# A change to a kernel

A Trainium2 kernel in raw Bass. Each change is traced through the code before it is run; then its result is given, and at the end why.

## The inputs

The reference program's inputs, by name, type and shape:

~~~text
L0_attn_x: float32 [16, 256, 128]
L0_attn_w_qkv: float32 [128, 384]
L0_attn_b_qkv: float32 [384]
L0_attn_w_out: float32 [128, 128]
L0_attn_b_out: float32 [128]
L0_attn_w1_rpe: float32 [1, 32]
L0_attn_b1_rpe: float32 [32]
L0_attn_w2_rpe: float32 [32, 16]
L0_attn_b2_rpe: float32 [16]
L0_ffn_router_weight: float32 [8, 128]
L0_ffn_router_bias: float32 [8]
L0_ffn_gate_up_proj: float32 [8, 128, 512]
L0_ffn_gate_up_bias: float32 [8, 512]
L0_ffn_down_proj: float32 [8, 256, 128]
L0_ffn_down_bias: float32 [8, 128]
L1_attn_qk_w: float32 [128, 256]
L1_attn_qk_b: float32 [256]
L1_attn_v_w: float32 [128, 128]
L1_attn_cproj_w: float32 [128, 128]
L1_attn_resid_gain: float32 [1, 16, 1, 1]
L1_attn_skip_gain: float32 [1, 16, 1, 1]
L1_attn_centre_gain: float32 [1, 16, 1, 1]
L1_ffn_W: float32 [128, 128]
L1_ffn_b: float32 [128]
L1_ffn_V_r: float32 [128, 32]
L1_ffn_C: float32 [128, 32]
~~~

## The kernel

This version passes the check below. Parts that the changes do not touch are left out, as marked.

~~~python
from contextlib import ExitStack
import concourse.bass as bass
from concourse import mybir
ALU = mybir.AluOpType
ACT = mybir.ActivationFunctionType
F32 = mybir.dt.float32
BF16 = mybir.dt.bfloat16
U32 = mybir.dt.uint32
I32 = mybir.dt.int32
AX = mybir.AxisListType
P = 128
B, T, D = 16, 256, 128
H, HD = 16, 8
Q4 = 4
NT = B * T // P
E, I = 8, 256
TOPK = 2
G = 8
# ... lines 19 to 25 left out
EPS = 1e-5
QSCALE = float(HD) ** -0.5
NEG = -1.0e30
PARTS = 3
# ... lines 30 to 33 left out
MROW = 96
REL = 512
TAB = 384
C_EYE, C_MA, C_MB = 0, P, 2 * P
# ... lines 38 to 48 left out
class Step:
# ... lines 50 to 57 left out
    def buf(self, d=0):
        return (self.k + d) % self.period
class Shared:
    pass
def build(nc, x_in, w_qkv, b_qkv, w_out, b_out, w1_rpe, b1_rpe, w2_rpe, b2_rpe, router_w, router_b,
          gu_w, gu_b, down_w, down_b, qk_w, qk_b, v_w, cproj_w, resid, skip, centre, f_w, f_b, f_v, f_c,
          consts, rel, out):
    with ExitStack() as ctx:
        def sb(name, shape, dt=F32):
            return ctx.enter_context(nc.sbuf_tensor(name, shape, dt))
        def sem(name):
            return ctx.enter_context(nc.semaphore(name))
        v = Shared()
        v.sem = sem
# ... lines 72 to 76 left out
        v.ps = ctx.enter_context(nc.psum_tensor("ps", [P, 8, 512], F32))
        v.x = sb("x", [P, NT, D])
        v.rows = sb("rows", [P, NT, D + 2])
        v.gate = v.rows[:, :, 0:D]
        v.xnT = sb("xnT", [P, NT * P])
        v.probs = sb("probs", [P, 8, 1024])
        v.qs = sb("qs", [P, 3, H, T], BF16)
        v.ks = sb("ks", [P, 3, H, T], BF16)
# ... lines 85 to 87 left out
        v.nothing = sb("nothing", [P, 2 * H])
# ... lines 89 to 91 left out
        v.cst = sb("cst", [P, C_ALL])
        v.eyeb = sb("eyeb", [P, P], BF16)
        v.maskA = sb("maskA", [P, P], BF16)
        v.maskB = sb("maskB", [P, P], BF16)
        v.wqk0 = sb("wqk0", [P, 2, P])
# ... lines 97 to 102 left out
        v.bo = sb("bo", [P, D])
        v.onesT = sb("onesT", [P, T])
        v.cols = sb("cols", [P, 8])
        v.rwT = sb("rwT", [P, E])
# ... lines 107 to 118 left out
        v.mx = sb("mx", [P, 3, 2, H])
# ... lines 120 to 127 left out
        v.stat = sb("stat", [P, 4, NT])
# ... lines 129 to 135 left out
        v.mv = v.probs[:, 6, 6 * NT:8 * NT].rearrange("p (k t n) -> p k t n", k=4, n=2)
# ... lines 137 to 145 left out
        first = attention(nc, v, 0, setup(nc, v))
# ... lines 147 to 153 left out
def setup(nc, v):
    sem = v.sem
    ps, cst, x, gate, xnT = v.ps, v.cst, v.x, v.gate, v.xnT
    at = [0]
# ... lines 158 to 193 left out
    router_mm, router_cp = sem("su_router_mm"), sem("su_router_cp")
# ... lines 195 to 197 left out
    ln, rs, shift, norm = sem("su_ln"), sem("su_rs"), sem("su_shift"), sem("su_norm")
# ... lines 199 to 204 left out
    def small_weights(dve):
        dve.wait_ge(small_mm, 1)
        nc.vector.tensor_scalar(v.cols[:, 0:1], ps[:, 2, 0:1], QSCALE, None, ALU.mult).then_inc(small_cp, 1)
        nc.vector.tensor_copy(v.cols[:, 1:3], ps[:, 2, 1:3]).then_inc(small_cp, 1)
        nc.vector.tensor_scalar(v.cols[:, 3:4], ps[:, 2, 3:4], QSCALE, None, ALU.mult).then_inc(small_cp, 1)
# ... lines 210 to 213 left out
        nc.vector.tensor_copy(bvb, v.cols[:, 2:3].broadcast_to([P, P])).then_inc(small_cp, 1)
    def small_results(dve):
        dve.wait_ge(small_mm, 2)
        nc.vector.tensor_copy(v.bo[:], ps[:, 3, 0:P]).then_inc(small_cp, 1)
# ... lines 218 to 220 left out
        nc.vector.tensor_scalar(v.gub[:, 2:4, :], rows_e[:, 2:4], 1.0, None, ALU.add).then_inc(small_cp, 1)
    def routing(dve, meanwhile):
        L, cand, one1, L2, one2, both, ew = (rt[:, k] for k in range(7))
        m1, m2, rk, gap = (small[:, NT * k:NT * k + NT] for k in range(4))
        cnt, tiles, ends = (small[:, 4 * NT + E * k:4 * NT + E * k + E] for k in range(3))
        rank = cst[:, C_RANK:C_RANK + E].unsqueeze(1).broadcast_to([P, NT, E])
        steps = [0]
        def step(ins):
            ins.then_inc(ro, 1)
# ... lines 230 to 239 left out
        dve.wait_ge(lg, G)
# ... lines 241 to 245 left out
        nc.vector.tensor_tensor(both, one1, one2, ALU.add).then_inc(chosen, 1)
        nc.vector.tensor_tensor(ew, L, wide(m1), ALU.subtract).then_inc(chosen, 1)
        nc.vector.tensor_tensor(gap, m2, m1, ALU.subtract).then_inc(chosen, 1)
# ... lines 249 to 265 left out
        for k, hot in enumerate((one1, one2)):
# ... lines 267 to 269 left out
            step(nc.vector.tensor_scalar(v.rowid[:, k, :], cst[:, C_ROWS:C_SPARE], float(k * B * T), None, ALU.add))
        own = one1.rearrange("p t e -> p (t e)")[0:1, 0:SLOT_TILES]
        step(nc.vector.tensor_scalar(own, cst[0:1, C_TILES + NT:C_ROWS], ends[0:1, 0:1], None, ALU.is_ge))
        for e in range(1, E - 1):
            step(nc.vector.scalar_tensor_tensor(own, cst[0:1, C_TILES + NT:C_ROWS], ends[0:1, e:e + 1], own,
                                                ALU.is_ge, ALU.add))
        step(nc.vector.tensor_copy(v.owner[:], own))
        dve.wait_ge(ex, 2)
        step(nc.vector.tensor_reduce(m2, ew, AX.X, ALU.add))
        step(nc.vector.reciprocal(v.wt[:, 0, :], m2))
        step(nc.vector.tensor_tensor(v.wt[:, 1, :], v.wt[:, 0, :], gap, ALU.mult))
        assert steps[0] == ROUTED
    def sync(sp):
# ... lines 283 to 285 left out
        sp.dma_start(cst[:, :], v.consts[:, :]).then_inc(c_load, 16)
# ... lines 287 to 320 left out
        sp.dma_start(v.slots_in[:, :].rearrange("(t p) d -> p t d", p=P),
                     zero.unsqueeze(1).broadcast_to([P, SLOT_TILES, D + 2])).then_inc(slots_zero, 16)
# ... lines 323 to 326 left out
        for i, src in enumerate((v.bias_r, v.bias_f)):
# ... lines 328 to 336 left out
    def gpsimd(pool, rests):
        for buf in range(3):
            nc.gpsimd.memset(v.qs[:, buf].bitcast(F32), 0.0).then_inc(zeroed, 1)
            nc.gpsimd.memset(v.ks[:, buf].bitcast(F32), 0.0).then_inc(zeroed, 1)
        nc.gpsimd.memset(v.vpad[:], 0.0).then_inc(zeroed, 1)
        nc.gpsimd.memset(v.nothing[:], 0.0).then_inc(zeroed, 1)
        pool.wait_ge(zeroed, 8)
        nc.gpsimd.memset(v.vpad[:].rearrange("p b c (i w) -> p (b c i) w", w=32)[:, :, HD:2 * HD], 1.0
                         ).then_inc(zeroed, 1)
        pool.wait_ge(zeroed, 9)
        nc.gpsimd.memset(v.ks[MROW:P].rearrange("p b h t -> p (b h t)").bitcast(F32), PAIR_OF_MINUS_ONES).then_inc(zeroed, 1)
        pool.wait_ge(zeroed, 10)
        rests()
        pool.wait_ge(slots_zero, 16)
        pool.wait_ge(ro, ROUTED)
    def vector(dve):
        nc.vector.memset(v.eps[:], EPS).then_inc(ln, 1)
# ... lines 354 to 359 left out
        layernorm_moments(nc, dve, v, ln, x_load, 0)
        layernorm_shift(nc, dve, v, rs, shift, 0)
        layernorm_moments(nc, dve, v, ln, x_load, 1)
        dve.wait_ge(r_load, 16 * R_LOADS)
        nc.vector.tensor_scalar(hid[0:RPE, :], relb, rpc[:, 0:1], rpc[:, 1:2], ALU.mult, ALU.add).then_inc(hidden, 1)
        layernorm_shift(nc, dve, v, rs, shift, 1)
# ... lines 366 to 369 left out
        layernorm_moments(nc, dve, v, ln, x_load, 2)
        dve.wait_ge(c_load, 16 * 3)
        nc.vector.tensor_copy(v.eyeb[:], eye).then_inc(copied, 1)
        nc.vector.tensor_copy(v.maskA[:], cst[:, C_MA:C_MA + P]).then_inc(copied, 1)
        layernorm_shift(nc, dve, v, rs, shift, 2)
        layernorm_moments(nc, dve, v, ln, x_load, 3)
        nc.vector.tensor_copy(v.maskB[:], cst[:, C_MB:C_MB + P]).then_inc(copied, 1)
        nc.vector.tensor_copy(flipb, flip).then_inc(copied, 1)
        layernorm_shift(nc, dve, v, rs, shift, 3)
# ... lines 379 to 382 left out
        for src, dst in ((wqkv, v.wqk0), (wqk, v.wqk1)):
# ... lines 384 to 391 left out
        nc.vector.tensor_copy(rowsp[:, 5, :].rearrange("p (h d) -> p h d", d=HD),
                              gains[0:1, 1, :].unsqueeze(2).broadcast_to([1, H, HD])).then_inc(copied, 1)
        nc.vector.tensor_scalar(rowsp[:, 6, :].rearrange("p (h d) -> p h d", d=HD),
                                gains[0:1, 2, :].unsqueeze(2).broadcast_to([1, H, HD]), -1.0, None, ALU.mult
                                ).then_inc(copied, 1)
        nc.vector.tensor_copy(v.wv0[:], wqkv[:, 2 * P:3 * P]).then_inc(copied, 1)
        nc.vector.tensor_tensor(v.wvs[:].rearrange("p (h d) -> p h d", d=HD),
                                v.wv1[:].rearrange("p (h d) -> p h d", d=HD),
                                gains[:, 0, :].unsqueeze(2).broadcast_to([P, H, HD]), ALU.mult).then_inc(copied, 1)
        dve.wait_ge(eb_load, 48)
        for c in range(PARTS):
            nc.vector.tensor_copy(b3[:, c, :], blast).then_inc(eb_parts, 1)
            if c < PARTS - 1:
                dve.wait_ge(eb_parts, 2 * c + 2)
                nc.vector.tensor_tensor(blast, blast, b3[:, c, :], ALU.subtract).then_inc(eb_parts, 1)
                dve.wait_ge(eb_parts, 2 * c + 3)
# ... lines 408 to 423 stand in the diff
        parts_one()
        parts_two()
        for k in range(2 * NB):
            act.wait_ge(tab_mm, k + 1)
            n = k % NB
            nc.scalar.activation(tabs[k // NB][:, 512 * n:512 * n + 512], ps[:, 4 + k % 3, :], ACT.Copy).then_inc(tab_cp, 1)
# ... lines 430 to 435 left out
    def tensor(pe, projections):
# ... lines 437 to 442 left out
        def small_columns():
            pe.wait_ge(copied, 5 + 4 + 13)
            for k in range(7):
                nc.tensor.matmul(ps[:, 2, k:k + 1], rowsp[:, k, :], v.ones[0:1, 0:1], start=True, stop=True)
            nc.tensor.matmul(ps[0:RANK, 2, 128:256], fv, eye, start=True, stop=True)
            nc.tensor.matmul(ps[0:RANK, 2, 256:384], fc, eye, start=True, stop=True)
            pe.wait_ge(eb_load, 48)
# ... lines 450 to 456 stand in the diff
                    pe.wait_ge(trc, g - 1)
                pe.wait_ge(norm, 4 * g + 4)
                for c in range(4):
                    mm = nc.tensor.transpose(ps[:, 4 + g % 2, P * c:P * c + P], gate[:, 4 * g + c, :], eye)
# ... lines 461 to 466 stand in the diff
                mm.then_inc(lg, 1)
            if g == 2:
                pe.wait_ge(copied, 5)
                pe.wait_ge(hidden, 6)
                for k in range(2):
                    nc.tensor.matmul(ps[0:H, k, :], w2p, hid[:, REL * k:REL * k + REL], start=True, stop=True).then_inc(bias_mm, 1)
# ... lines 473 to 475 left out
        for k in range(2 * NB):
# ... lines 477 to 486 left out
            if k == 3:
                pe.wait_ge(chosen, 1)
                both = rt[:, 5].rearrange("p t e -> p (t e)")
                nc.tensor.matmul(ps[:, 0, 0:NT * E], cst[:, C_BEFORE:C_BEFORE + P], both, start=True, stop=True)
# ... lines 491 to 494 left out
def layernorm_moments(nc, dve, v, ln, x_load, k):
    dve.wait_ge(x_load[k // 2], 16)
    for c in range(8):
        nc.vector.bn_stats(v.bst[:, k, c, :], v.x[:, 8 * k + c, :]).then_inc(ln, 1)
    dve.wait_ge(ln, 1 + 16 * k + 8)
    for c in range(8):
        nc.vector.bn_aggr(v.mv[:, k, c, :], v.bst[:, k, c, :]).then_inc(ln, 1)
def layernorm_shift(nc, dve, v, rs, shift, k):
    r, m = v.stat[:, 2, 8 * k:8 * k + 8], v.stat[:, 3, 8 * k:8 * k + 8]
    dve.wait_ge(rs, k + 1)
    nc.vector.reciprocal(r, r).then_inc(shift, 1)
    dve.wait_ge(shift, 2 * k + 1)
    nc.vector.scalar_tensor_tensor(m, v.mv[:, k, :, 0], -1.0, r, ALU.mult, ALU.mult).then_inc(shift, 1)
def layernorm_root(nc, act, v, ln, rs, k):
    act.wait_ge(ln, 1 + 16 * (k + 1))
    nc.scalar.activation(v.stat[:, 2, 8 * k:8 * k + 8], v.mv[:, k, :, 1], ACT.Sqrt, bias=v.eps[:, 0:1]).then_inc(rs, 1)
def layernorm_apply(nc, act, v, shift, norm, g):
    act.wait_ge(shift, 2 * (g // 2 + 1))
    for t in range(4 * g, 4 * g + 4):
        nc.scalar.activation(v.gate[:, t, :], v.x[:, t, :], ACT.Identity, bias=v.stat[:, 3, t:t + 1],
                             scale=v.stat[:, 2, t:t + 1]).then_inc(norm, 1)
def pipeline(eng, body, first, loop, rounds, last, period, count, between=None):
    for k in range(first, loop):
# ... lines 518 to 525 left out
def experts(nc, v, before):
    sem = v.sem
    ps, cst, wgu, wdn, biases = v.ps, v.cst, v.wgu, v.wdn, v.biases
    eye = cst[:, C_EYE:C_EYE + P]
    at = [0]
    def take(n):
        at[0] += n
        return v.probs[:].rearrange("p a b -> p (a b)")[:, at[0] - n:at[0]]
# ... lines 534 to 559 left out
    def stored(eng, s, d):
        eng.wait_ge(y_store[s.buf(d) % 4], 16 * (2 * s.turn(d) + s.buf(d) // 4 + 1))
    def sync(sp):
        def body(s):
            if s.has(1):
                b = s.buf(1)
# ... lines 566 to 575 left out
    def tensor(pe):
        held = {}
        def body(s):
            if s.has(1):
                b = s.buf(1)
# ... lines 581 to 584 left out
            if s.has():
                b = s.buf() % 2
# ... lines 587 to 590 left out
                for c in range(4):
                    mm = nc.tensor.matmul(ps[:, b, P * c:P * c + P], stage[:, b, P * c:P * c + P], xgT[:, b, :],
                                          start=True, stop=True)
                mm.then_inc(gu_full, 1)
            if s.has(-2):
                e2 = owner(pe, nc.tensor, held, s, -2)
                b = s.buf(-2) % 2
# ... lines 598 to 610 left out
    def scalar(act):
        held = {}
        def body(s):
            if s.has(1):
                b = s.buf(1) % 2
# ... lines 616 to 619 left out
                nc.scalar.activation(xgT[:, b, :], ps[:, 2 + b, 0:P], ACT.Copy).then_inc(x_evac, 1)
                nc.scalar.activation(stage[:, b, :], wgu[:, bass.ds(e1, 1), :].rearrange("p a n -> p (a n)"), ACT.Copy
                                     ).then_inc(staged, 1)
            if s.has():
                b = s.buf() % 2
# ... lines 625 to 628 left out
            if s.has(-2):
                b = s.buf(-2)
# ... lines 631 to 634 left out
                nc.scalar.activation(yo[:, b % 4, :], ps[:, 4 + b % 2, 0:D], ACT.Copy, scale=share[:, b:b + 1]
# ... lines 636 to 639 left out
    def vector(dve):
        held = {}
        def body(s):
            if s.has():
                b = s.buf() % 2
# ... lines 645 to 649 left out
                for c in range(4):
                    dst = (gt if c < 2 else up)[:, b, P * (c % 2):P * (c % 2) + P]
                    nc.vector.tensor_scalar(dst, ps[:, b, P * c:P * c + P], v.gub[:, c, bass.ds(e, 1)],
                                            LIMIT if c < 2 else LIMIT + 1.0, ALU.add, ALU.min).then_inc(clipped, 1)
            if s.has(-1):
                b = s.buf(-1) % 2
# ... lines 656 to 659 left out
                nc.vector.scalar_tensor_tensor(ac[:, b, :], up[:, b, :], 1.0 - LIMIT, gl[:, b, :], ALU.max, ALU.mult
# ... lines 661 to 663 left out
                b = s.buf(-1)
                nc.vector.tensor_tensor(rows[:, b:b + 1], xg[:, b, D:D + 1], cst[:, C_SPARE + b:C_SPARE + b + 1], ALU.max
# ... lines 666 to 668 left out
    def gpsimd(pool):
        def body(s):
            if s.has(-3):
                pool.wait_ge(y_evac, s.n(-3) + 1)
                pool.wait_ge(row_done, s.n(-3) + 1)
            if s.has(-1):
                b = s.buf(-1)
                pool.wait_ge(x_full, s.n(-1) + 1)
                nc.gpsimd.tensor_tensor(share[:, b:b + 1], xg[:, b, D + 1:D + 2], v.nothing[:, 0:1], ALU.add
                                        ).then_inc(weighed, 1)
            if s.has(-3):
                b = s.buf(-3)
                nc.gpsimd.indirect_dma_start(v.mixed[:, :], bass.IndirectOffsetOnAxis(ap=rows[:, b:b + 1], axis=0),
                                             yo[:, b % 4, :], None).then_inc(y_store[b % 4], 16)
        before[1](pool)
        run(pool, body)
    return sync, gpsimd, vector, scalar, tensor
def middle(nc, v, before):
    sem = v.sem
    ps, gate, x, xnT, cst, stat = v.ps, v.gate, v.x, v.xnT, v.cst, v.stat
    eye = cst[:, C_EYE:C_EYE + P]
    fb = v.biases[:, E * P:BIASES * P]
    flat = v.probs[:].rearrange("p a b -> p (a b)")
    ys = flat[:, 0:4096].rearrange("p (g k n) -> p g k n", g=4, k=TOPK)
    bst = flat[:, 4096:4144].rearrange("p (g t k) -> p g t k", g=2, t=4)
    mv = flat[:, 4144:4176].rearrange("p (g t k) -> p g t k", g=4, t=4)
    got = [sem(f"mi_loaded{i}") for i in range(4)]
    cleared = sem("mi_stacks_cleared")
    mix, s1 = sem("mi_mix"), sem("mi_silu")
# ... lines 698 to 704 stand in the diff
        return a[:, 4 * g:4 * g + 4, :]
    def four(a):
        return a.rearrange("p (t d) -> p t d", d=D)
    def sync(sp):
        before[0](sp)
        for g in range(G):
            if g >= 4:
                sp.wait_ge(res, RES * (g - 4) + 1)
            for k in range(TOPK):
# ... lines 714 to 720 stand in the diff
        pool.wait_ge(halved, 1)
        def mixture(g):
# ... lines 723 to 759 stand in the diff
            for c in range(4):
# ... lines 761 to 788 stand in the diff
        def ffn_silu(g):
            act.wait_ge(fm, g + 1)
# ... lines 791 to 806 stand in the diff
        def turn(g):
            pe.wait_ge(nrm, 4 * (g + 1))
            if g >= 3:
                pe.wait_ge(trc, g - 2)
            for c in range(4):
                mm = nc.tensor.transpose(ps[:, g % 3, P * c:P * c + P], gate[:, 4 * g + c, :], eye)
            mm.then_inc(tr, 1)
        def product(g):
# ... lines 815 to 817 left out
            nc.tensor.matmul(ps[:, 3 + g % 4, :], v.onesb[:], fb.unsqueeze(1).broadcast_to([P, 4, D]),
                             start=True, stop=False, skip_group_check=True)
            for c in range(4):
                t = 4 * g + c
                o = ps[:, 3 + g % 4, D * c:D * c + D]
                mm = nc.tensor.matmul(o, xnT[:, P * t:P * t + P], v.feff[:], start=False, stop=True,
                                      skip_group_check=True)
            mm.then_inc(fm, 1)
        for g in range(G + 1):
            if g < G:
# ... lines 828 to 834 stand in the diff
    return sync, gpsimd, vector, scalar, tensor
class Units:
    def __init__(self, count, lead):
        self.count = count
        self.order = [("A", j) for j in range(lead)]
        for j in range(count - lead):
            self.order += [("B", j), ("A", j + lead)]
        self.order += [("B", j) for j in range(count - lead, count)]
    def exists(self, k, kind):
        return 0 <= (k if kind == "A" else k - 1) < B
    def slot(self, k, pos):
# ... lines 846 to 855 left out
def attention(nc, v, layer, ahead_of=None):
    U = Units(8, 4) if layer == 0 else Units(6, 3)
    NU = U.count
    ps, x, gate, xnT, probs, qs, ks = v.ps, v.x, v.gate, v.xnT, v.probs, v.qs, v.ks
    vpad, cols, xb, cum, ev, raw, rec = v.vpad, v.cols, v.xb, v.cum, v.ev, v.raw, v.rec
    qkf, qkr, qk3, mx, mres, m3, mT = v.qkf, v.qkr, v.qk3, v.mx, v.mres, v.m3, v.mT
    rden, on, yt, eyeb, maskA, maskB = v.rden, v.on, v.yt, v.eyeb, v.maskA, v.maskB
    wqk, wo = (v.wqk0, v.wo0) if layer == 0 else (v.wqk1, v.wo1)
    bq, bk = (0, 1) if layer == 0 else (3, 4)
    ring = ps[:, 0:6, :].rearrange("p (s b) n -> p s (b n)", s=3)
    od = ps[:, 6, :]
    misc = ps[:, 7, :]
    def sem(name):
        return v.sem(f"l{layer}_{name}")
    full = {"A": sem("a_full"), "B": sem("b_full")}
    used = {"A": sem("a_used"), "B": sem("b_used")}
    exp_done = sem("exp_done") if layer == 0 else used["B"]
    pv_done = sem("pv_done")
    if layer == 0:
        taken, biased = sem("b_taken"), sem("b_biased")
    qk_full, v_full = sem("qk_full"), sem("v_full")
# ... lines 877 to 879 left out
    s1_done, r1_done, s2_done, s3_done = sem("s1"), sem("r1"), sem("s2"), sem("s3")
# ... lines 881 to 891 left out
    else:
        e_full, e_evac, shaped = sem("e_full"), sem("e_evac"), sem("shaped")
        masked = sem("masked")
        fin_done = sem("fin")
        out_st = sem("out_st")
    STACK_DMAS = 2
    first = Step(-2, 0, 3, B)
# ... lines 899 to 909 left out
    MISC = ["QK", "V", "E", "Y", "M"] if layer else ["QK", "V", "Y", "M"]
# ... lines 911 to 915 left out
    def misc_free(eng, s, use):
        at = MISC.index(use)
        for back in range(0, -3, -1):
            for m in reversed(MISC[:at] if back == 0 else MISC):
# ... lines 920 to 922 left out
    def heads_of(kind, j):
        if layer == 0:
            return range(4 * (j // 2), 4 * (j // 2) + 4), j % 2, T
        if j < 4:
            return range(4 * j, 4 * j + 4), (1 if kind == "A" else 0), T
        return range(8 * (j - 4), 8 * (j - 4) + 8), (0 if kind == "A" else 1), P
    def apart(k):
        return ASIDE if k >= HELP else ()
    def freed(s, d, j):
        m, aside = s.n(d), apart(s.k + d)
        if not aside:
            return used["B"], NU * (m - 1) + j + 1
        if j in aside:
            return taken, len(aside) * (m - HELP) + aside.index(j) + 1
        before = sum(i not in aside for i in range(j))
        return used["B"], NU * (HELP - 1) + (NU - len(aside)) * (m - HELP) + before + 1
# ... lines 939 to 944 left out
    def sync(sp):
        def ahead(*counts):
            return [c if isinstance(c, int) else sp.snap(sp.to_reg(c)) for c in counts]
        def stacks(s):
            b = s.buf(1)
            stored, scored = ahead(16 * PART_DMAS * (s.n(1) + 1), NU * (s.n(-2) + 1))
# ... lines 951 to 956 stand in the diff
        def parts(s, c):
            b = s.buf(2)
            (done,) = ahead(s.n(2) + 1)
            sp.wait_ge((s1_done, s2_done, s3_done)[c], done)
            for a in range(2):
                sp.dma_start(v.parts_d[b, a, PART_ROWS[a][c]].rearrange("r p t -> p r t"),
                             qk3[:, a, c, :].unsqueeze(1).broadcast_to([P, PARTS - c, T])
# ... lines 964 to 988 left out
        def inverses_in(s):
            (written,) = ahead(16 * (s.n(INV) + 1))
            sp.wait_ge(rec_st, written)
            sp.dma_start(rden[:], v.rec_d[:, :].unsqueeze(1).broadcast_to([H, HD, T])).then_inc(rec_ld, 16)
        def maxima(s):
            b = s.buf()
            (turned,) = ahead(s.n() + 1)
            sp.wait_ge(mt_evac, turned)
            sp.dma_start(qs[MROW:MROW + PARTS, b].rearrange("c h (u p) -> c (h u) p", p=P), mT[:]
# ... lines 998 to 1027 left out
                    inverses_in(s)
                if s.has(2):
                    parts(s, 2)
                if s.has(-2):
                    sums_in(s)
                if s.has():
                    maxima(s)
# ... lines 1035 to 1042 stand in the diff
            sp.wait_ge(v.b_zero, 1)
            sp.dma_start(v.biases[0:PARTS, :], v.bias3_d[:].rearrange("c r n -> c (r n)")).then_inc(v.b_load, 16)
            sp.wait_ge(pv_done, NU * B)
            def division(k):
                if k == 6:
                    sums_in(last)
                    outputs_in(last)
# ... lines 1050 to 1055 left out
    def rest_one(eng, ops, s):
        eng.wait_ge(s1_done, s.n(2) + 1)
        ops.tensor_tensor(qkr[:], qkf[:], qk3[:, :, 0, :], ALU.subtract).then_inc(r1_done, 1)
    def rest_two(eng, ops, s):
        eng.wait_ge(s2_done, s.n(2) + 1)
        ops.tensor_tensor(qk3[:, :, 2, :], qkr[:], qk3[:, :, 1, :], ALU.subtract).then_inc(s3_done, 1)
    def parts_gpsimd(pool, s):
        m = mx[:, s.buf()].rearrange("p t h -> p h t")
        nothing = v.nothing[:].rearrange("p (h t) -> p h t", t=2)
        n = 4 * s.n()
        pool.wait_ge(used["A"], NU * (s.n() + 1))
        pool.wait_ge(mt_full, s.n(-1) + 1)
        nc.gpsimd.tensor_tensor(m3[:, 0], m, nothing, ALU.add).then_inc(max_parts, 1)
        pool.wait_ge(max_parts, n + 1)
        nc.gpsimd.tensor_tensor(mres[:], m, m3[:, 0], ALU.subtract).then_inc(max_parts, 1)
        pool.wait_ge(max_parts, n + 2)
        nc.gpsimd.tensor_tensor(m3[:, 1], mres[:], nothing, ALU.add).then_inc(max_parts, 1)
        pool.wait_ge(max_parts, n + 3)
        nc.gpsimd.tensor_tensor(m3[:, 2], mres[:], m3[:, 1], ALU.subtract).then_inc(max_parts, 1)
    def bias_aside(pool, s, n, j):
        heads, c, _ = heads_of("B", j)
# ... lines 1077 to 1079 left out
        nc.gpsimd.tensor_tensor(p, p, v.tabB[:, heads[0]:heads[0] + 4, off:off + T], ALU.add).then_inc(biased, 1)
    def gpsimd(pool):
        def rests():
            rest_one(pool, nc.gpsimd, first)
            rest_two(pool, nc.gpsimd, first)
        if layer == 0:
            ahead_of[1](pool, rests)
            for k in range(TOPK):
                if k:
                    pool.wait_ge(sorted_in, 16 * NT)
                nc.gpsimd.tensor_copy(v.rows[:, :, D:D + 1], v.rowid[:, k].unsqueeze(2)).then_inc(labelled, 1)
                nc.gpsimd.tensor_copy(v.rows[:, :, D + 1:D + 2], v.wt[:, k].unsqueeze(2)).then_inc(labelled, 1)
# ... lines 1092 to 1101 left out
        def scale(s):
# ... lines 1103 to 1106 left out
            nc.gpsimd.tensor_tensor(on[:], raw[:], rden[:], ALU.mult).then_inc(on_done, 1)
        def running_mean(s):
            pool.wait_ge(e_evac, 2 * (s.n(DIV) + 1))
            nc.gpsimd.tensor_tensor(cum[:], cum[:], v.share, ALU.mult).then_inc(shaped, 1)
            pool.wait_ge(shaped, 2 * s.n(DIV) + 1)
            nc.gpsimd.tensor_tensor(on[:], on[:], cum[:], ALU.add).then_inc(shaped, 1)
        def residual(s):
            y = yt[:].rearrange("p (c d) -> p c d", c=2)
            pool.wait_ge(y_evac, s.n(DIV) + 1)
            nc.gpsimd.tensor_tensor(y, x[:, bass.ds(s.n(DIV) * 2, 2), :], y, ALU.add).then_inc(fin_done, 1)
        def second_body(s):
            if s.has(DIV):
                scale(s)
            if s.has():
                tokens(s)
            if s.has(2):
                rest_one(pool, nc.gpsimd, s)
                rest_two(pool, nc.gpsimd, s)
            if s.has(DIV):
                running_mean(s)
            if s.has():
                parts_gpsimd(pool, s)
            if s.has(DIV):
                residual(s)
        def body(s):
            if s.has() and s.k >= HELP:
                tokens(s)
            if s.has(2) and (layer or s.k >= HELP):
                rest_one(pool, nc.gpsimd, s)
            for n, j in enumerate(apart(s.k)):
                if n == 1 and s.has(2):
                    rest_two(pool, nc.gpsimd, s)
                if n == 2 and s.has():
                    parts_gpsimd(pool, s)
                if s.has(-1):
                    bias_aside(pool, s, n, j)
# ... lines 1143 to 1156 stand in the diff
        def add_bias(s, j, slot):
            heads, c, _ = heads_of("B", j)
            off = P * (1 - c)
            dve.wait_ge(full["B"], NU * s.n(-1) + j + 1)
            if s.has(-2):
                dve.wait_ge(pv_done, NU * s.n(-2) + j + 1)
            nc.vector.tensor_tensor(probs[:, j, :].rearrange("p (h n) -> p h n", n=T),
                                    ring[:, slot].rearrange("p (h n) -> p h n", n=T),
                                    v.tabB[:, heads[0]:heads[0] + 4, off:off + T], ALU.add).then_inc(used["B"], 1)
# ... lines 1166 to 1168 left out
        def scale(s):
# ... lines 1170 to 1173 left out
            nc.vector.tensor_tensor(on[:], raw[:], rden[:], ALU.mult).then_inc(on_done, 1)
        def add_shape(s):
# ... lines 1176 to 1178 left out
            nc.vector.tensor_tensor_scan(cum[:], v.onesT[:], misc[:, 0:T], 0.0, ALU.mult, ALU.add).then_inc(e_evac, 1)
            dve.wait_ge(on_done, s.n(DIV) + 1)
            nc.vector.scalar_tensor_tensor(on[:], misc[:, 0:T], cols[:, 5:6], on[:], ALU.mult, ALU.add
                                           ).then_inc(e_evac, 1)
        def causal(s, j, slot):
            dve.wait_ge(full["B"], NU * s.n(-1) + j + 1)
            diagonal = ring[:, slot].rearrange("p (h n) -> p h n", n=T)[:, :, 0:P]
            nc.vector.tensor_tensor(diagonal, diagonal, maskB[:].unsqueeze(1).broadcast_to([P, 4, P]), ALU.add
                                    ).then_inc(masked, 1)
        def maximum_parts(s):
            m = mx[:, s.buf()].rearrange("p t h -> p h t")
            n = 4 * s.n()
            dve.wait_ge(used["A"], NU * (s.n() + 1))
# ... lines 1192 to 1195 left out
            nc.vector.tensor_tensor(mres[:], m, m3[:, 0], ALU.subtract).then_inc(max_parts, 1)
# ... lines 1197 to 1199 left out
            nc.vector.tensor_tensor(m3[:, 2], mres[:], m3[:, 1], ALU.subtract).then_inc(max_parts, 1)
        def project(s):
# ... lines 1202 to 1204 left out
            g = gate[:, bass.ds(s.n(DIV) * 2, 2), :]
            if layer == 0:
                if s.k == 3:
                    dve.wait_ge(sorted_in, 16 * TOPK * NT)
                nc.vector.tensor_tensor(g, o, v.bo[:].unsqueeze(1).broadcast_to([P, 2, D]), ALU.add).then_inc(y_evac, 1)
            else:
                if s.has(DIV - 1):
                    dve.wait_ge(out_st, 16 * (s.n(DIV - 1) + 1))
                nc.vector.tensor_tensor(y, o, g, ALU.mult).then_inc(y_evac, 1)
        def body(s):
            for pos, (kind, j) in enumerate(U.order):
                if pos == SCALE and s.has(DIV):
                    scale(s)
                if layer and pos == 8 and s.has(DIV):
                    add_shape(s)
                if U.exists(s.k, kind):
                    if kind == "A":
                        maximum(s, j, U.slot(s.k, pos))
                    elif layer == 0 and j not in apart(s.k):
                        add_bias(s, j, U.slot(s.k, pos))
                    elif layer and j < 4:
                        causal(s, j, U.slot(s.k, pos))
                if kind == "A" and j == NU - 1 and s.has() and (layer == 0 and s.k < HELP):
# ... lines 1228 to 1230 left out
                if layer == 0 and s.has(2):
                    if pos == 4 and s.k < HELP:
                        rest_one(dve, nc.vector, s)
                    if pos == 7 and s.k < HELP:
                        rest_two(dve, nc.vector, s)
                if pos == PROJECT and s.has(DIV):
                    project(s)
            if layer == 0 and s.k == B:
                dve.wait_ge(full["A"], NU * B)
                nc.vector.memset(v.biases.bitcast(F32), 0.0).then_inc(v.b_zero, 1)
        ahead_of[2](dve)
        emit(dve, body)
        if layer == 0:
            def division(k):
                if k == 0:
                    scale(last)
# ... lines 1247 to 1250 left out
                if k == 6:
                    scale(drained)
                    project(drained)
            late.vector = division
    def scalar(act):
        def parts_one(s):
# ... lines 1257 to 1259 left out
            nc.scalar.activation(qkf[:, 0], misc[:, 0:T], ACT.Identity, bias=cols[:, bq:bq + 1], scale=QSCALE
                                 ).then_inc(qk_evac, 1)
            nc.scalar.activation(qkf[:, 1], misc[:, T:2 * T], ACT.Identity, bias=cols[:, bk:bk + 1]
# ... lines 1263 to 1266 left out
            nc.scalar.activation(qk3[:, :, 0, :], qkf[:], ACT.Copy).then_inc(s1_done, 1)
        def parts_two(s):
            act.wait_ge(r1_done, s.n(2) + 1)
            nc.scalar.activation(qk3[:, :, 1, :], qkr[:], ACT.Copy).then_inc(s2_done, 1)
        def values(s):
            b = s.buf()
# ... lines 1273 to 1277 left out
            for c in range(2):
                nc.scalar.activation(dst[:, 4 * c:4 * c + 4, :, 0:HD],
                                           pv[:, c, :].rearrange("p (q i d) -> p q i d", q=4, i=4), ACT.Copy
                                     ).then_inc(v_evac, 1)
        def max_rows(s):
# ... lines 1283 to 1285 left out
            nc.scalar.activation(mT[:], misc[0:PARTS * 2 * H, 0:P // 2].bitcast(BF16), ACT.Copy).then_inc(mt_evac, 1)
        def exponential(s, j, slot):
# ... lines 1288 to 1293 left out
            else:
# ... lines 1295 to 1300 left out
                nc.scalar.activation(probs[:, j, :], ring[:, slot], ACT.Exp).then_inc(exp_done, 1)
        def take(s, j, slot):
# ... lines 1303 to 1305 left out
            nc.scalar.activation(probs[:, j, :], ring[:, slot], ACT.Copy).then_inc(taken, 1)
        def outputs(s):
# ... lines 1308 to 1310 left out
            nc.scalar.activation(ev[:].rearrange("p r t -> p (r t)"), od, ACT.Copy).then_inc(ev_done, 1)
# ... lines 1312 to 1315 left out
        def body(s):
            if layer == 0 and s.k < HELP and s.has():
                if s.has(-1):
                    act.wait_ge(v_full, s.n(-1) + 1)
                nc.scalar.activation(xb[:], xnT[:, bass.ds(s.n() * T, T)], ACT.Copy).then_inc(xb_done, 1)
            for pos, (kind, j) in enumerate(U.order):
# ... lines 1322 to 1325 left out
                if kind == "B" and U.exists(s.k, kind):
                    for what, i in (SEQ[j] if apart(s.k) else (("exp", j),)):
                        if what == "take":
                            take(s, i, U.slot(s.k, pos))
                        else:
                            exponential(s, i, U.slot(s.k, pos))
# ... lines 1332 to 1347 left out
        ahead_of[3](act, lambda: parts_one(first), lambda: parts_two(first))
        if layer:
            act.wait_ge(v.transposed, G)
# ... lines 1351 to 1353 left out
    def tensor(pe):
        def batch_tokens(s, d):
            return xnT[:, bass.ds(s.n(d) * T, T)]
        def slot_free(s, pos):
            former = U.before(s.k, pos)
            if former:
                kind, j, back = former
                if kind == "A":
                    pe.wait_ge(used["A"], NU * s.n(back) + j + 1)
                else:
                    pe.wait_ge(*freed(s, back, j))
        def first_pass(s, pos, j):
            b, o = s.buf(), ring[:, U.slot(s.k, pos)]
            heads, t, w = heads_of("A", j)
# ... lines 1368 to 1370 left out
            for n, h in enumerate(heads):
                last = n == len(heads) - 1
                q = qs[0:MROW, b, h, P * t:P * t + P]
                at = o[:, w * n:w * n + w]
                if layer == 0:
                    if n % 2 == 0:
                        off = P * (1 - t)
                        nc.tensor.matmul(o[:, T * n:T * n + 2 * T], eyeb[:], v.tabA[:, h:h + 2, off:off + T],
                                         start=True, stop=False, skip_group_check=True)
                    mm = nc.tensor.matmul(at, q, ks[0:MROW, b, h, :], start=False, stop=True, skip_group_check=True)
                elif w == T:
                    if n % 2 == 0:
                        diagonal = o[:, T * n:T * n + 2 * T].rearrange("p (h t) -> p h t", t=T)[:, :, P:T]
                        nc.tensor.matmul(diagonal, eyeb[:], maskA[:].unsqueeze(1).broadcast_to([P, 2, P]),
                                         start=True, stop=False, skip_group_check=True)
                    mm = nc.tensor.matmul(at, q, ks[0:MROW, b, h, :], start=False, stop=True, skip_group_check=True)
                else:
                    if n % 4 == 0:
                        nc.tensor.matmul(o[:, P * n:P * n + 4 * P], eyeb[:], maskA[:].unsqueeze(1).broadcast_to([P, 4, P]),
                                         start=True, stop=False, skip_group_check=True)
                    mm = nc.tensor.matmul(at, q, ks[0:MROW, b, h, 0:P], start=False, stop=True, skip_group_check=True)
                if last:
                    mm.then_inc(full["A"], 1)
        def second_pass(s, pos, j):
            b, o = s.buf(-1), ring[:, U.slot(s.k, pos)]
            heads, c, w = heads_of("B", j)
            if j == 0:
                pe.wait_ge(max_ld, 16 * (s.n(-1) + 1))
            slot_free(s, pos)
            for n, h in enumerate(heads):
                k = ks[0:MROW + PARTS, b, h, P * c:P * c + P]
                at = o[:, w * n:w * n + w]
                if w == T:
                    mm = nc.tensor.matmul(at, k, qs[0:MROW + PARTS, b, h, :], start=(n % 2 == 0), stop=True, skip_group_check=True)
                else:
                    if n % 4 == 0:
                        nc.tensor.matmul(o[:, P * n:P * n + 4 * P], eyeb[:], maskB[:].unsqueeze(1).broadcast_to([P, 4, P]),
                                         start=True, stop=False, skip_group_check=True)
                    mm = nc.tensor.matmul(at, k, qs[0:MROW + PARTS, b, h, P:T], start=False, stop=True, skip_group_check=True)
                if n == len(heads) - 1:
                    mm.then_inc(full["B"], 1)
        def values(s, d, j):
            b = s.buf(d)
            heads, c, w = heads_of("B", j)
# ... lines 1415 to 1420 left out
            for n, h in enumerate(heads):
                i, q = h // 4, h % 4
                at = 32 * i - 16 * (i // 2)
                mm = nc.tensor.matmul(od[32 * q:32 * q + 32, T * (i % 2) + t0:T * (i % 2) + T],
                                      vpad[:, b, 4 * c + q, at:at + 32], probs[:, j, w * n:w * n + w],
                                      start=(j == 0 and i == 0), stop=(j == NU - 1), skip_group_check=True)
            mm.then_inc(pv_done, 1)
        def projections(s):
            misc_free(pe, s, "QK")
            for a in range(2):
                mm = nc.tensor.matmul(misc[:, T * a:T * a + T], wqk[:, a, :], batch_tokens(s, 2), start=True, stop=True)
            mm.then_inc(qk_full, 1)
        def outputs(s):
# ... lines 1434 to 1438 left out
            for c in range(2):
                mm = nc.tensor.matmul(misc[:, D * c:D * c + D], on[:, P * c:P * c + P], wo[:], start=True, stop=True)
            mm.then_inc(y_full, 1)
        def turn_maxima(s):
            misc_free(pe, s, "M")
            pe.wait_ge(max_parts, 4 * (s.n() + 1))
            nc.tensor.transpose(misc[0:PARTS * 2 * H, 0:P // 2].bitcast(BF16),
                                m3[:].rearrange("p c h t -> p (c h t)"), eyeb[:]).then_inc(mt_full, 1)
        def body(s):
            for pos, (kind, j) in enumerate(U.order):
# ... lines 1449 to 1453 left out
                if pos == V and s.has():
# ... lines 1455 to 1457 left out
                    for c in range(2):
                        mm = nc.tensor.matmul(misc[:, P * c:P * c + P], xb[:, P * c:P * c + P], w,
                                              start=True, stop=True)
                    mm.then_inc(v_full, 1)
# ... lines 1462 to 1468 left out
                if U.exists(s.k, kind):
                    (first_pass if kind == "A" else second_pass)(s, pos, j)
# ... lines 1471 to 1475 left out
        ahead_of[4](pe, lambda: projections(first))
# ... lines 1477 to 1492 left out
def _constants():
# ... lines 1494 to 1499 left out
    c[:, C_MA:C_MA + P] = np.where(n <= p, 0.0, NEG)
    c[:, C_MB:C_MB + P] = np.where(n >= p, 0.0, NEG)
# ... lines 1502 to 1527 left out
    shape = inputs["L0_attn_x"].shape
# ... lines 1529 to 1532 left out
~~~

## The check

Each version is built for the chip and then run in the instruction-level simulator with its race detector on. The run must end, and the outputs must be finite and agree with the reference within bounds. A version can fail by a data race, a semaphore race, a deadlock, NaN or inf, wrong values, a read of memory that it has not written, or a refusal by the build. The simulator fills memory that was never written with NaN and refuses most reads of bytes that still belong to an earlier tile.

## Change 1, to the kernel above

~~~diff
--- before.py
+++ after.py
@@ -408,16 +408,18 @@
         small_weights(dve)
         routing(dve, small_results)
     def scalar(act, parts_one, parts_two):
-        act.wait_ge(router_mm, 1)
-        nc.scalar.activation(v.rwT[:], ps[:, 3, 0:E], ACT.Copy).then_inc(router_cp, 1)
         def transposed(groups):
             for g in groups:
                 act.wait_ge(tr, g + 1)
                 nc.scalar.activation(xnT[:, 512 * g:512 * g + 512], ps[:, 4 + g % 2, :], ACT.Copy).then_inc(trc, 1)
+        layernorm_root(nc, act, v, ln, rs, 0)
         for g in range(G):
-            if g % 2 == 0:
-                layernorm_root(nc, act, v, ln, rs, g // 2)
+            if g % 2 == 1 and g < G - 1:
+                layernorm_root(nc, act, v, ln, rs, g // 2 + 1)
             layernorm_apply(nc, act, v, shift, norm, g)
+            if g == 0:
+                act.wait_ge(router_mm, 1)
+                nc.scalar.activation(v.rwT[:], ps[:, 3, 0:E], ACT.Copy).then_inc(router_cp, 1)
             transposed(range(max(g - 1, 0), g))
         transposed(range(G - 1, G))
         act.wait_ge(small_cp, 7)
@@ -450,7 +452,6 @@
             nc.tensor.transpose(ps[:, 2, 384:384 + 4 * E], braw[0:4 * E, :], eye[0:4 * E, 0:4 * E]).then_inc(small_mm, 1)
         pe.wait_ge(c_load, 16 * 3)
         nc.tensor.transpose(ps[:, 3, 0:E], rw, eye[0:E, 0:E]).then_inc(router_mm, 1)
-        pe.wait_ge(router_cp, 1)
         for g in range(G + 1):
             if g < G:
                 if g >= 2:
@@ -461,6 +462,8 @@
                 mm.then_inc(tr, 1)
             if g >= 1:
                 pe.wait_ge(trc, g)
+                if g == 1:
+                    pe.wait_ge(router_cp, 1)
                 for t in range(4 * g - 4, 4 * g):
                     mm = nc.tensor.matmul(ps[:, 3, 2 * P + E * t:2 * P + E * t + E], xnT[:, P * t:P * t + P], v.rwT[:],
                                           start=(t == 0), stop=True, skip_group_check=True)
@@ -698,7 +701,7 @@
     scaled = sem("mi_scaled")
     res, nrm = sem("mi_residual"), sem("mi_normalise")
     fin = sem("mi_scale_and_shift")
-    RES = 9
+    RES = 11
     halved = sem("mi_exponent")
     tr, trc, fm, gd = sem("mi_tr"), sem("mi_trc"), sem("mi_ffn"), sem("mi_gate")
     def tiles(a, g):
@@ -714,7 +717,7 @@
                 first = SPARE + B * T * k + 4 * P * g
                 sp.dma_start(four(ys[:, g % 4, k]),
                              v.mixed[first:first + 4 * P, :].rearrange("(c p) d -> p c d", p=P)).then_inc(got[g % 4], 16)
-    def gpsimd(pool):
+    def gpsimd(pool, rest_one, rest_two):
         before[1](pool)
         minus_half = flat[:, 4176:4180]
         nc.gpsimd.memset(minus_half, -0.5).then_inc(halved, 1)
@@ -723,37 +726,36 @@
             y, z = ys[:, g % 4, 0], ys[:, g % 4, 1]
             pool.wait_ge(got[g % 4], 32 * (g // 4 + 1))
             nc.gpsimd.tensor_tensor(y, y, z, ALU.add).then_inc(mix, 1)
-        def gated(g):
-            z = four(ys[:, g % 4, 1])
-            pool.wait_ge(s1, g + 1)
-            nc.gpsimd.tensor_tensor(z, four(ys[:, g % 4, 0]), tiles(gate, g), ALU.mult).then_inc(scaled, 1)
         def scale_and_shift(g):
             r, m = stat[:, 2, 4 * g:4 * g + 4], stat[:, 3, 4 * g:4 * g + 4]
             pool.wait_ge(res, RES * (g + 1))
-            nc.gpsimd.tensor_scalar(r, mv[:, g % 4, 0:4, 1], EPS, None, ALU.add).then_inc(fin, 1)
-            pool.wait_ge(fin, 3 * g + 1)
-            nc.gpsimd.tensor_tensor(r, r, minus_half, ALU.pow).then_inc(fin, 1)
-            pool.wait_ge(fin, 3 * g + 2)
+            nc.gpsimd.tensor_tensor(r, mv[:, g % 4, 0:4, 1], minus_half, ALU.pow).then_inc(fin, 1)
+            pool.wait_ge(fin, 2 * g + 1)
             nc.gpsimd.tensor_tensor(m, mv[:, g % 4, 0:4, 0], r, ALU.mult).then_inc(fin, 1)
-        for g in range(G + 2):
+        for g in range(G + 1):
             if g < G:
                 mixture(g)
-            if 1 <= g <= G:
-                gated(g - 1)
-            if g >= 2:
-                scale_and_shift(g - 2)
-            if g in (5, 6):
-                nc.gpsimd.memset(v.qs[:, g - 4].bitcast(F32), 0.0).then_inc(cleared, 1)
+            if g >= 1:
+                scale_and_shift(g - 1)
+            if g in (3, 4):
+                nc.gpsimd.memset(v.qs[:, g - 2].bitcast(F32), 0.0).then_inc(cleared, 1)
+            if g == 5:
+                nc.gpsimd.memset(v.ks[:, 1].bitcast(F32), 0.0).then_inc(cleared, 1)
+            if g == 6:
+                rest_one()
             if g == 7:
-                nc.gpsimd.memset(v.ks[:, 1].bitcast(F32), 0.0).then_inc(cleared, 1)
+                rest_two()
         nc.gpsimd.tensor_scalar(v.share, v.share, v.cols[:, 6:7], None, ALU.mult).then_inc(cleared, 1)
         pool.wait_ge(cleared, 4)
         nc.gpsimd.memset(v.ks[MROW:P, 1].bitcast(F32), PAIR_OF_MINUS_ONES).then_inc(cleared, 1)
     def vector(dve):
         before[2](dve)
         def residual(g):
+            z = four(ys[:, g % 4, 0])
+            dve.wait_ge(s1, g + 1)
+            nc.vector.tensor_tensor(z, z, tiles(gate, g), ALU.mult).then_inc(scaled, 1)
             dve.wait_ge(scaled, g + 1)
-            nc.vector.tensor_tensor(tiles(x, g), tiles(x, g), four(ys[:, g % 4, 1]), ALU.add).then_inc(res, 1)
+            nc.vector.tensor_tensor(tiles(x, g), tiles(x, g), z, ALU.add).then_inc(res, 1)
         def moments(g):
             n = RES * g + 1
             dve.wait_ge(res, n)
@@ -761,28 +763,28 @@
                 nc.vector.bn_stats(bst[:, g % 2, c, :], x[:, 4 * g + c, :]).then_inc(res, 1)
             dve.wait_ge(res, n + 4)
             if g >= 4:
-                dve.wait_ge(fin, 3 * (g - 3))
+                dve.wait_ge(fin, 2 * (g - 3))
             for c in range(4):
                 nc.vector.bn_aggr(mv[:, g % 4, c, :], bst[:, g % 2, c, :]).then_inc(res, 1)
-        def normalise(g):
-            z = tiles(gate, g)
-            dve.wait_ge(fin, 3 * g + 3)
-            for c in range(4):
-                t = 4 * g + c
-                nc.vector.tensor_scalar(gate[:, t, :], x[:, t, :], stat[:, 2, t:t + 1], stat[:, 3, t:t + 1],
-                                        ALU.mult, ALU.subtract).then_inc(nrm, 1)
-        for g in range(G + 1):
-            if g < G:
-                residual(g)
-                moments(g)
-            if g >= 1:
-                normalise(g - 1)
+            mean, var = mv[:, g % 4, 0:4, 0], mv[:, g % 4, 0:4, 1]
+            dve.wait_ge(res, n + 8)
+            nc.vector.tensor_scalar(var, var, EPS, None, ALU.add).then_inc(res, 1)
+            nc.vector.tensor_scalar(mean, mean, -1.0, None, ALU.mult).then_inc(res, 1)
+        for g in range(G):
+            residual(g)
+            moments(g)
     def scalar(act, parts_one, parts_two):
         before[3](act)
         def mixture_silu(g):
             y = ys[:, g % 4, 0]
             act.wait_ge(mix, g + 1)
             nc.scalar.activation(y, y, ACT.Silu).then_inc(s1, 1)
+        def normalise(g):
+            act.wait_ge(fin, 2 * (g + 1))
+            for c in range(4):
+                t = 4 * g + c
+                nc.scalar.activation(gate[:, t, :], x[:, t, :], ACT.Identity, bias=stat[:, 3, t:t + 1],
+                                     scale=stat[:, 2, t:t + 1]).then_inc(nrm, 1)
         def transposed(g):
             act.wait_ge(tr, g + 1)
             nc.scalar.activation(xnT[:, 512 * g:512 * g + 512], ps[:, g % 3, :], ACT.Copy).then_inc(trc, 1)
@@ -791,16 +793,18 @@
             nc.scalar.activation(tiles(gate, g), four(ps[:, 3 + g % 4, :]), ACT.Silu).then_inc(gd, 1)
         for g in range(2):
             mixture_silu(g)
-        for g in range(G + 1):
+        for g in range(G + 2):
+            if g < G:
+                normalise(g)
             if g + 2 < G:
                 mixture_silu(g + 2)
-            if g < G:
-                transposed(g)
-            if g >= 1:
-                ffn_silu(g - 1)
+            if 1 <= g <= G:
+                transposed(g - 1)
+            if g >= 2:
+                ffn_silu(g - 2)
             if g == 4:
                 parts_one()
-            if g == 5:
+            if g == 6:
                 parts_two()
     def tensor(pe, projections):
         before[4](pe)
@@ -828,7 +832,7 @@
                 turn(g)
             if g >= 1:
                 product(g - 1)
-            if g == 3:
+            if g == 2:
                 projections()
         pe.wait_ge(gd, G)
     v.transposed, v.cleared = trc, cleared
@@ -951,6 +955,8 @@
             sp.wait_ge(part_st, stored)
             if s.has(-2):
                 sp.wait_ge(full["B"], scored)
+            if layer and s.k == 0:
+                sp.wait_ge(v.cleared, 5)
             for a, stack in ((0, qs), (1, ks)):
                 sp.dma_start(stack[0:QROWS, b].rearrange("r h t -> r (h t)"),
                              v.parts_d[b, a].rearrange("r (d h) t -> (r d) (h t)", d=HD)).then_inc(stack_ld[b], 16)
@@ -1035,8 +1041,6 @@
         ahead_of[0](sp)
         for c in range(PARTS):
             parts(first, c)
-        if layer:
-            sp.wait_ge(v.cleared, 5)
         emit(sp, body)
         if layer == 0:
             outputs_out(last)
@@ -1143,14 +1147,20 @@
             if s.has(2) and (layer or s.k >= HELP) and not apart(s.k):
                 rest_two(pool, nc.gpsimd, s)
         if layer:
-            ahead_of[1](pool)
+            ahead_of[1](pool, lambda: rest_one(pool, nc.gpsimd, first), lambda: rest_two(pool, nc.gpsimd, first))
             pool.wait_ge(v.cleared, 5)
-            second_body(first)
         emit(pool, second_body if layer else body)
     def vector(dve):
         def maximum(s, j, slot):
             heads, t, w = heads_of("A", j)
             dve.wait_ge(full["A"], NU * s.n() + j + 1)
+            if layer:
+                nc.vector.tensor_copy(v.bo[:, 0:1], v.nothing[:, 0:1])
+                for n, h in enumerate(heads):
+                    ins = nc.vector.tensor_tensor_reduce(v.bo[:].bitcast(BF16)[:, 0:w], ring[:, slot, w * n:w * n + w], v.wqk0[:].rearrange("p a n -> p (a n)")[:, T - w:T],
+                                                         1.0, NEG, ALU.add, ALU.max, mx[:, s.buf(), t, h:h + 1])
+                ins.then_inc(used["A"], 1)
+                return
             nc.vector.tensor_reduce(mx[:, s.buf(), t, heads[0]:heads[-1] + 1],
                                     ring[:, slot].rearrange("p (h n) -> p h n", n=w), AX.X, ALU.max
                                     ).then_inc(used["A"], 1)
~~~

### Trace

1. The hunks, in order.
- Setup `scalar`: each root after root(0) is issued one group earlier; the `rwT` copy moves behind `layernorm_apply(0)` (`rs`, `shift`, `router_mm`, `router_cp`, bank 3).
- Setup `tensor`, two hunks: `pe.wait_ge(router_cp, 1)` moves to `g == 1`.
- `RES` goes from 9 to 11.
- Middle `gpsimd`: `gated` is removed; `fin` counts 2 per group; the memsets move; `rest_one` and `rest_two` are added.
- Middle `vector`: the gate multiply, the EPS add and the negated mean arrive; `normalise` leaves.
- Middle `scalar`: `normalise` arrives (`nrm`, `fin`); the loop is shifted; `parts_two` moves to `g == 6`.
- Middle `tensor`: `projections()` moves to `g == 2`.
- `stacks`: the `v.cleared` wait moves in; it leaves the sync prologue.
- Attention `gpsimd`: `second_body(first)` is replaced by the two lambdas.
- `maximum`, layer 1: a `tensor_copy` into `v.bo[:, 0:1]`, then `tensor_tensor_reduce` with output `v.bo` as BF16, inputs `ring` and `v.wqk0`, accumulator `mx`.

2. Setup roots. ScalarE order: root(0), apply(0), router copy, root(1), apply(1), transposed(0), apply(2), transposed(1), root(2), and so on to root(3) at `g == 5`. Root(1) waits `ln >= 33`, which VectorE gives in moments(1), after shift(0), which needs only `rs >= 1`. Root(2) waits `ln >= 49`, moments(2), behind shift(1) (`rs >= 2`, already given) and `r_load`. Root(3) waits `ln >= 65`, behind shift(2) and `c_load`. No wait points backwards.

3. Router copy. It reads `ps[:, 3, 0:E]` after `router_mm >= 1`. TensorE's next bank 3 write is the logits matmul at `g == 1`, now behind `pe.wait_ge(router_cp, 1)`, which also orders its read of `v.rwT`. Before that wait TensorE writes only banks 4 and 5. Closed by that wait.

4. `res` count per group: residual 1, `bn_stats` 4, `bn_aggr` 4, two `tensor_scalar` 2: 11, equal to `RES`. For `g = 0`, `n = 1`, the waits are 1, 5, 9; GpSimd waits 11. For `g = 7`, `n = 78`, waits 78, 82, 86; GpSimd waits 88, the total. `sp.wait_ge(res, RES * (g - 4) + 1)` gives 1 at `g = 4`: the add of group 0, last reader of `ys[:, 0, 0]`. `ys[:, 0, 1]` is last read by mixture(0), ordered through `mix`, `s1`, `scaled`.

5. Arithmetic. `r = (var + EPS) ** -0.5`, `m = (-mean) * r`, ScalarE gives `x * r + m`, the normalised value. `fin` reaches `2 * (g + 1)` after scale_and_shift(g), as `normalise` waits. `dve.wait_ge(fin, 2 * (g - 3))` at `g = 4` is 2: slot 0 of `mv` has been read. `normalise(g)` overwrites `gate` tiles that residual(g) read; the chain `scaled`, `res`, `fin` orders them.

6. Can the middle hang? ScalarE normalise(g) needs scale(g), issued at GpSimd trip `g + 1` after mixture(g+1), which needs only a load. ScalarE silu(g+2) at trip g needs mixture(g+2), behind scale(g), which is done. mixture(4) needs `res >= 1`. `rest_one` (GpSimd trip 6, after scale(5)) waits `s1_done` from `parts_one` at ScalarE trip 4, which needs `fin >= 10`, turn(3), product(2) and `projections`; all precede. `parts_two` at trip 6 waits `r1_done`, given at GpSimd trip 6; normalise(6) before it needs scale(6), which GpSimd issues at trip 7 before `rest_two` waits `s2_done`. The chain runs through. `projections()` at `g == 2` follows `pe.wait_ge(trc, g - 2)` only from `g >= 3`; the waits of `product` (lines 815 to 817) are left out, so its order against `xnT[:, 0:256]` rests on unseen lines.

7. `cleared` still counts three memsets, the `share` scale and the last memset: 5. The moved wait sits in `stacks` under `s.k == 0`, where the DMA writes buffer `s.buf(1) = 1`. `qs[:, 1]` and `ks[:, 1]` are then guarded. If `emit` also runs step -1, it writes buffer 0, which the middle does not clear; the loop bounds are left out.

8. `maximum`, operands. `v.bo` is `[P, D]` fp32, 256 BF16 columns, so `0:w` fits for `w = 256` and `128`. `ring[:, slot, w*n:w*n+w]` tops at 4 × 256 or 8 × 128 = 1024. One input is PSUM, one SBUF, which is the most the Trainium skill ("PSUM — Partial Sum Buffer") allows from PSUM. The Trainium skill does not say whether a builder takes a BF16 main output with an fp32 accumulator here.

9. Who writes `v.wqk0`? The setup loop `for src, dst in ((wqkv, v.wqk0), (wqk, v.wqk1))`. In the printed lines it holds layer 0's projection weights, and no hunk of the diff rewrites it. So each score row gets a weight row added before the maximum: `mx` is the row maximum plus a bounded offset. The maximum is only a shift: it goes through `mT` into `qs[MROW:MROW + PARTS]` against the minus-ones rows of `ks`, and cancels in the division by the sums. With small weights the result stays finite and right. `causal` and `second_pass` still add `maskB`, so causality holds.

10. Neighbours on VectorE. In `causal`/`maximum` order for layer 1, A0 issues the copy into `v.bo[:, 0:1]`, then four reductions, each writing `v.bo` BF16 columns `0:256`. For A4, eight reductions write `0:128`. Only the last has `.then_inc(used["A"], 1)`; no `dve.wait_ge` stands between the copy and the first reduction, between reductions, or between A0's last and A1's copy (`full["A"]` comes from TensorE). Are these writes to the same bytes ordered? The Trainium skill ("VectorE: DVE Perf Modes") states that the drain between two VectorE operations is no visibility fence, and measures this for read after write; for write after write it gives only a strictly first-in-first-out queue. Nothing reads `v.bo` in layer 1: `project` reads it only under `layer == 0`. The data are unharmed, but five to nine writes per call land on the same bytes with no semaphore. The copy carries no increment at all. Elsewhere this kernel puts a wait even between same-engine writes, as in `pool.wait_ge(zeroed, 9)` before the second `ks` memset and `pool.wait_ge(cleared, 4)`.

11. `mx` readers. `parts_gpsimd` waits `used["A"] >= NU * (s.n() + 1)`. The increment hangs on the last reduction of each unit, six per batch as before. The same page says an accumulator output is a second instruction; the earlier heads' writes to `mx` are covered only through queue order behind the last one.

12. Weighing. Counts, waits and arithmetic of steps 2 to 7 close. The new `maximum` is where the risk lies. A refusal of the new instruction by the build would come first, but no printed line or rule shows one. The unordered writes to `v.bo` occur on every schedule, at the first layer 1 `maximum` call: the copy and the first `tensor_tensor_reduce` both write bytes 0 to 3 of each partition with no semaphore between them. Wrong values from `v.wqk0` are unlikely by step 9. The forecast is a data race on `v.bo`, with a real chance that same-engine writes in queue order are accepted and the version passes.

Verdict before the run: it fails with a data race (chance of passing: 36 in 100).

### Result

The version failed with a data race.

~~~text
RaceCondition: Single-core race (core 0)
WRITE(bo) without proper synchronization with prior op WRITE(bo) which is DVE instruction #976, but this WRITE is only synchronized with DVE instructions through #975.
Prior Instruction I-4245 : DVE TensorCopy wait:S[l1_a_full]>=1 out=[dt.float32@bo_set:[[128, 128], [1, 1]]] in=[dt.float32@nothing_set:[[32, 128], [1, 1]]] 
Current Instruction I-4246 : DVE TENSOR_TENSOR_REDUCE_ADD_MAX out=[dt.bfloat16@bo_set:[[256, 128], [1, 256]], dt.float32@mx_set+16:[[96, 128], [1, 1]]] in=[dt.float32@ps_set:[[4096, 128], [1, 256]], dt.float32@wqk0_set:[[256, 128], [1, 256]], -1000000000000000000000000000000, 1] isa_opcode=174 verify=True op_name=TENSOR_TENSOR_REDUCE_ADD_MAX rd1_en=True subdim=0 shape=CustomDveShape.TTSS imm2=0.0 row=1 perf_max=0 stateful=False 
~~~

## Trying a fix

Step 10 found this. DVE #976 is I-4245, the copy into `bo`; I-4246, the first reduction, rewrites those bytes while synchronised only through #975. The later reductions and calls share the slip, so every write needs a completion wait on its predecessor; `bo` has no room for separate outputs.

~~~diff
--- before.py
+++ after.py
@@ -897,4 +897,5 @@
         e_full, e_evac, shaped = sem("e_full"), sem("e_evac"), sem("shaped")
         masked = sem("masked")
+        reduced = sem("reduced")
         fin_done = sem("fin")
         out_st = sem("out_st")
@@ -1156,9 +1157,12 @@
             dve.wait_ge(full["A"], NU * s.n() + j + 1)
             if layer:
-                nc.vector.tensor_copy(v.bo[:, 0:1], v.nothing[:, 0:1])
+                base = 2 * H * s.n() + (4 * j if j < 4 else 16 + 8 * (j - 4))
+                dve.wait_ge(used["A"], NU * s.n() + j)
+                nc.vector.tensor_copy(v.bo[:, 0:1], v.nothing[:, 0:1]).then_inc(reduced, 1)
                 for n, h in enumerate(heads):
+                    dve.wait_ge(reduced, base + n + 1)
                     ins = nc.vector.tensor_tensor_reduce(v.bo[:].bitcast(BF16)[:, 0:w], ring[:, slot, w * n:w * n + w], v.wqk0[:].rearrange("p a n -> p (a n)")[:, T - w:T],
                                                          1.0, NEG, ALU.add, ALU.max, mx[:, s.buf(), t, h:h + 1])
-                ins.then_inc(used["A"], 1)
+                    ins.then_inc(used["A"] if n == len(heads) - 1 else reduced, 1)
                 return
             nc.vector.tensor_reduce(mx[:, s.buf(), t, heads[0]:heads[-1] + 1],
~~~

Each call adds one copy and all but its last reduction to `reduced`: 4 for each of four units, 8 for each of two, 32 per batch. The last reduction raises `used["A"]`, which the next copy awaits. This chain also covers the earlier heads' `mx` writes and `ring` reads. New risks are one more semaphore, more register-valued waits in the loop, and a second fault in layer 1, such as the values added from `v.wqk0`. The count itself closes, so passing is likelier than not. Chance of passing: 72 in 100.

The patched version passed the check.

The run confirms that ordering the writes to `v.bo` cures the reported race and that no second fault shows in the check; it was not run on a chip. The patch keeps the whole change. Its counts rest on `s.n()`, whose definition is among the left-out lines. The copy, whose result has no reader in the printed lines, stays.

## Why change 1 failed

The rule comes from the message: two VectorE writes to the same bytes race, even though both are on one engine, unless the second is synchronized with the first. Before the change, `maximum` issued one `tensor_reduce` per unit, into its own `mx` columns, and left `v.bo` alone.

The Trainium skill ("VectorE: DVE Perf Modes") measures the same-engine hazard for read after write. On the printed lines nothing reads either write, so the report shows missing order and not a spoiled value.

The trace in hindsight. Step 10 decided it, and step 12 named the reported pair and bytes. One attribution in step 10 is false: the "strictly first-in-first-out queue" is stated in "PSUM — Partial Sum Buffer", not on the cited VectorE page. The counts of steps 2 to 8 hold.

The result settles step 8: the build took the BF16 output beside an fp32 accumulator. The patched version gives each earlier reduction its own increment, so the `mx` writes of step 11 no longer rest on queue order alone. Steps 6 and 7 rested on left-out lines; the patched version keeps those changes and passed. Step 9's "With small weights" was a guess, but the patched version still adds the `v.wqk0` values and its outputs stayed within bounds on the check's inputs.

To carry over. When a change adds instructions, list the bytes each one writes, scratch outputs included, through any `bitcast`, and compare them with the neighbouring writes on the same engine. The race check reports two overlapping VectorE writes when no completion wait or explicit drain orders the second after the first, even when nothing reads the result.
